# A change to a kernel

A Trainium2 kernel in raw Bass. Each change is traced through the code before it is run; then its result is given, and at the end why.

## The inputs

From the reference program:

~~~python
kernel_name = 'mk_recurrent_d4_jaxref_r8_2ce68c'
~~~

The reference program's inputs, by name, type and shape:

~~~text
L0_attn_x: float32 [8, 512, 128]
L0_attn_w_disp: float32 [128, 256]
L0_attn_b_disp: float32 [256]
L0_attn_w_val: float32 [128, 128]
L0_attn_b_val: float32 [128]
L0_attn_rel_pos_emb: float32 [32, 16]
L0_attn_w_state: float32 [16, 16]
L0_attn_b_state: float32 [16]
L0_attn_w_strain: float32 [16, 16]
L0_attn_b_strain: float32 [16]
L0_attn_w_state_i: float32 [16, 16]
L0_attn_w_state_j: float32 [16, 16]
L0_attn_w_pos: float32 [16, 16]
L0_attn_w_bond_out: float32 [16, 1]
L0_attn_b_bond_out: float32 [1]
L0_attn_w_damage: float32 [16, 16]
L0_attn_b_damage: float32 [16]
L0_attn_w_damage_out: float32 [16, 1]
L0_attn_b_damage_out: float32 [1]
L0_attn_w_cproj: float32 [128, 128]
L0_attn_b_cproj: float32 [128]
L0_ffn_router_w: float32 [8, 128]
L0_ffn_lora_down: float32 [8, 16, 128]
L0_ffn_lora_up: float32 [8, 128, 16]
L1_attn_w_lqkv: float32 [64, 192]
L1_attn_b_lqkv: float32 [192]
L1_attn_w_gqkv: float32 [64, 192]
L1_attn_b_gqkv: float32 [192]
L1_attn_w_comp: float32 [512, 128]
L1_attn_b_comp: float32 [128]
L1_attn_w_lproj: float32 [64, 64]
L1_attn_b_lproj: float32 [64]
L1_attn_w_gproj: float32 [64, 64]
L1_attn_b_gproj: float32 [64]
L1_attn_w_gate: float32 [128, 2]
L1_attn_b_gate: float32 [2]
L1_ffn_rw1: float32 [128, 512]
L1_ffn_rb1: float32 [512]
L1_ffn_rw2: float32 [512, 8]
L1_ffn_rb2: float32 [8]
L1_ffn_W1: float32 [8, 128, 512]
L1_ffn_b1: float32 [8, 512]
L1_ffn_W2: float32 [8, 512, 128]
L1_ffn_b2: float32 [8, 128]
L2_attn_W_qkv: float32 [384, 128]
L2_attn_W_out: float32 [128, 128]
L2_attn_b_out: float32 [128]
L2_ffn_gate_w: float32 [16, 128]
L2_ffn_w1: float32 [16, 64, 128]
L2_ffn_w3: float32 [16, 64, 128]
L2_ffn_w2: float32 [16, 128, 64]
L2_ffn_sw1: float32 [64, 128]
L2_ffn_sw3: float32 [64, 128]
L2_ffn_sw2: float32 [128, 64]
L3_attn_Wq: float32 [16, 128, 8]
L3_attn_bq: float32 [16, 8]
L3_attn_Wk: float32 [16, 128, 8]
L3_attn_bk: float32 [16, 8]
L3_attn_Wv: float32 [16, 128, 8]
L3_attn_bv: float32 [16, 8]
L3_attn_Wo: float32 [16, 8, 128]
L3_attn_bo: float32 [16, 128]
L3_attn_gate: float32 [16]
L3_ffn_gate_w: float32 [64, 128]
L3_ffn_gate_bias: float32 [64]
L3_ffn_We_gate: float32 [64, 128, 64]
L3_ffn_We_up: float32 [64, 128, 64]
L3_ffn_We_down: float32 [64, 64, 128]
L3_ffn_Ws_gate: float32 [128, 64]
L3_ffn_Ws_up: float32 [128, 64]
L3_ffn_Ws_down: float32 [64, 128]
~~~

## The kernel

This version passes the check below. Parts that the changes do not touch are left out, as marked.

~~~python
from contextlib import ExitStack
import numpy as np
import concourse.bass as bass
from concourse import mybir
B, T, C = 8, 512, 128
P = 128
NT = T // P
NH, HD, BD, HOR = 16, 8, 16, 32
FF, E1 = 512, 8
NF = FF // P
E2, K2 = 16, 4
E3, G3, TG3, K3 = 64, 8, 4, 8
R1 = 4
LN_EPS = 1e-5
LD = C // 2
NEG, GONE = -1e30, -3e38
HI3 = 2.5
BAND = P + HOR
PAD = HOR
# ... lines 20 to 25 stand in the diff
ACT = mybir.ActivationFunctionType
AX = mybir.AxisListType
def shape_constants():
    p = np.arange(P)
    col = lambda n: np.arange(n)[None]
    c = {}
    c["ident"] = np.eye(P)
# ... lines 33 to 51 left out
    at, where = 0, {}
    for k, v in c.items():
        where[k] = (at, at + v.shape[1])
        at += v.shape[1]
# ... lines 56 to 71 stand in the diff
    "z_stored2": 16, "z_stored3": 16,
}
PROLOGUE = ["w_consts", "w_nat", "w_small", "w_late", "scratch_zero", "nat_zero", "zero_ready", "pool_pro", "wt_ready",
            "wt_out", "pro_mm", "rd16", "act_pro", "dve_pro"]
FINAL = ["fin_w", "fin_n", "fin_sqrt", "fin_dve", "fin_fac", "fin_mm", "fin_w2", "fin_in0", "fin_in1", "fin_used0",
         "fin_used1", "fin_out0", "fin_out1", "fin_y", "fin_c"]
def at(name, b, n):
    return b * PER[name] + n
def s1_items(c):
    nt = c["n"] // P
    step = 1 if c["causal"] else 2
    return [(n, list(range(j, j + step))) for n in range(c["nh"]) for j in range(0, nt, step)]
def s2_items(c):
    return [(g, i, pr) for g in range(c["nh"] // 4) for i in range(c["n"] // P) for pr in range(2)]
ATTN = {"0": None, "L": dict(nh=8, n=T, causal=True), "G": dict(nh=8, n=P, causal=True), "A": dict(nh=16, n=T, causal=False)}
def tagged(name, tag, b, n):
    before = 0
    for t, c in ATTN.items():
        if t == tag:
            break
        if t == "G" and name in ("stacked", "q_out", "k_out"):
            continue
        if c is None:
            before += 1 if name in ("os", "den", "on", "proj") else 0
        else:
            before += {"qk_ps": 2, "qk": 2, "s1": len(s1_items(c)), "max": len(s1_items(c)), "s2": len(s2_items(c)),
                       "p": len(s2_items(c)), "pv": len(s2_items(c)) // 2, "stacked": 96,
                       "nm_in": 48, "on": 1, "q_out": 48, "k_out": 80}.get(name, 1)
    return at(name, b, before + n)
def paired(name, l, b, n):
    each = 1 if name in ("sc_ps", "cb", "ct_ps", "ct") else E2 // 2 + 1
    return at(name, b, n + (each if l == 3 else 0))
def build(nc, a, out):
# ... lines 105 to 107 left out
    with ctx:
        def sb(name, shape, dt=FP32):
            return ctx.enter_context(nc.sbuf_tensor(name, shape, dt))
        S = {}
        for name in list(PER) + PROLOGUE + FINAL:
            S[name] = ctx.enter_context(nc.semaphore(name))
        def wait_alone(e, value):
            e.lower_val(value)
            e.wait_ge(S["nat_zero"], 1)
        stage_no = iter(range(1000))
        def stage_turn(e, b):
            r = e.alloc_register(f"turn{next(stage_no)}")
            e.reg_mov(r, b)
            v = e.snap(r)
            e.free_register(r)
            return v
        e_dram = nc.dram_tensor("e_scratch", (P, 4, T + HOR), FP32).ap()
        z_dram = nc.dram_tensor("band_scratch", (NT, NH, P, BAND), FP32).ap()
        q_dram = nc.dram_tensor("q_scratch", (NH, 3, HD, T), BF16).ap()
# ... lines 127 to 132 stand in the diff
        n_dram = nc.dram_tensor("norm_scratch", (2, 8, B, T), FP32).ap()
        CN = sb("consts", [P, NC])
        cn = lambda k: CN[:, where[k][0]:where[k][1]]
        ident = cn("ident")
        identb = sb("identb", [P, P], BF16)
        maskb = sb("maskb", [P, 2, P], BF16)
        hot64b = sb("hot64b", [P, 64], BF16)
        hot16b = sb("hot16b", [48, 16], BF16)
        WT = sb("WT", [P, 36, P])
# ... lines 142 to 159 left out
        wqkv1 = sb("wqkv1", [LD, 2, 3 * LD])
        wcomp = sb("wcomp", [P, R1, LD])
        ROWS = sb("ROWS", [P, 128 + 128 + 64 + 64 + 256 + 2 + 128 + 128 + 64 + 64 + 64])
        rc = {}
# ... lines 164 to 185 left out
        XT = sb("XT", [P, T])
# ... lines 187 to 192 left out
        U = sb("U", [P, RING * 4 * T])
# ... lines 194 to 196 left out
        UB = U[:, :].bitcast(BF16)
        QS = UB[:, 0:NH * T].rearrange("p (n t) -> p n t", n=NH)
        KS = UB[:, NH * T:2 * NH * T].rearrange("p (n t) -> p n t", n=NH)
        wslot = [U[:, s + 2 * FF * i:s + 2 * FF * (i + 1)].rearrange("p (k f) -> p k f", k=2)
                 for s in (NH * T // 4, 3 * NH * T // 4, NH * T) for i in range(2)][0:WSLOTS]
        QSG, KSG = [UB[:, (2 * RING - 1) * 2 * T * 2 + 8 * P * i:(2 * RING - 1) * 2 * T * 2 + 8 * P * (i + 1)]
                    .rearrange("p (n t) -> p n t", n=8) for i in range(2)]
        nat = U[:, 0:NTILE * P].rearrange("p (k c) -> p k c", k=NTILE)
        D = sb("D", [P, 8 * T + 256])
# ... lines 206 to 211 left out
        RC = D[:, 4 * T:6 * T].rearrange("p (h t) -> p h t", h=2)
        PT = D[:, 0:8 * T].rearrange("p (s q t) -> p s q t", s=4, q=2)
        HB = D[:, 0:8 * T].rearrange("p (s f t) -> p s f t", s=2, f=NF)
        DT = sb("DT", [P, 2, PAD + T])
        PP = sb("PP", [P, 2, PAD + T])
        EP = sb("EP", [P, 2, PAD + T])
        QE = sb("QE", [P, 2, T])
        OS = QE
        VP = sb("VP", [P, NT, NH, 32])
        MX = sb("MX", [P, NT, NH])
        LO = sb("LO", [P, NT, C])
        HT = LO[:, :, :].rearrange("p j c -> p (j c)")
        MT = HT[0:16, :]
# ... lines 225 to 230 left out
        GT = sb("GT", [P, NT, 64])
        GS = sb("GS", [P, NT, 8])
        GM = sb("GM", [P, NT, 8])
        SM = sb("SM", [P, NT])
# ... lines 235 to 237 left out
        SPL = D[:, 0:3 * T].bitcast(BF16).rearrange("p (a k t) -> p a k t", a=2, k=3)
        NMF = sb("NMF", [P, NT, NH])
        NM = sb("NM", [P, NT, 3 * NH], BF16)
        NMT = sb("NMT", [3 * NH, T], BF16)
        CGT = sb("CGT", [LD, P])
        GO = sb("GO", [P, LD])
        PR = sb("PR", [P, NT, 2])
        SCT = EP[0:E1, 0, PAD:]
        KV = D[:, 0:NT * 2 * C].rearrange("p (j k c) -> p j k c", j=NT, k=2)
        KVT = D[:, 1024:1024 + C]
# ... lines 248 to 253 stand in the diff
        AV = PP[:, :, PAD:]
        PSall = ctx.enter_context(nc.psum_tensor("PS", [P, 8, T], FP32))
        PS = lambda k: PSall[:, k, :]
        PSB = lambda k: PSall[:, k, :].bitcast(BF16)
        loaded = {}
        def sp_prologue(e):
            def load(dst, src, name):
                e.dma_start(dst, src, allow_slow_non_contiguous=True).then_inc(S[name], 16)
# ... lines 262 to 429 left out
        bcol = lambda k: WT[:, T_B, k:k + 1]
# ... lines 431 to 446 left out
            e.tensor_tensor(RS[:, :], VE[:, :], half[:, :], ALU.pow).then_inc(S["rstd"], 1)
# ... lines 448 to 461 left out
        def damage_add(e, i):
            g, u, h, c, _ = item(i)
            src = EP[:, h, :]
# ... lines 465 to 468 left out
        def pe_l0(e, b):
# ... lines 470 to 490 left out
            for i in range(32):
                g, u, h, c, kind = item(i)
                bank = g % 2 + 4 * kind
                if c == 0 and g >= 2:
                    e.wait_ge(S["logit_out"], at("logit_out", b, 2 * (g - 2) + kind + 1))
# ... lines 496 to 501 left out
            e.wait_ge(S["logit"], at("logit", b, 1))
            for j in range(NT):
                for h in range(2):
                    for u in range(2):
                        last = e.transpose(PS(j)[:, 256 * h + 128 * u:256 * h + 128 * u + P], BS[:, 2 * u + h, P * j:P * j + P], ident)
                last.then_inc(S["logit_t"], 1)
            for j in range(NT):
                e.wait_ge(S["lmax"], at("lmax", b, j + 1))
                last = e.transpose(PS(4)[0:NH, P * j:P * j + P], MX[:, j, :], ident)
# ... lines 511 to 523 stand in the diff
                e.wait_ge(S[f"band{j}"], at(f"band{j}", b, 16))
                for h in range(2):
                    for r in range(2):
                        for q in range(4):
# ... lines 528 to 530 left out
                last.then_inc(S["band_used"], 1)
            pe_heads_out(e, b, "0", 2, T, WCP, PS(0), C)
        def pe_heads_out(e, b, tag, nh, n, w, dst, width):
# ... lines 534 to 537 left out
            last.then_inc(S["den"], 1)
# ... lines 539 to 549 left out
        def act_l0(e, b):
            b = stage_turn(e, b)
            for h in range(2):
                e.wait_ge(S["disp_ps"], at("disp_ps", b, h + 1))
                e.activation(DT[:, h, PAD:], PS(4 + h), ACT.Identity, bias=bcol(36 + h)).then_inc(S["disp"], 1)
            for h in range(2):
                e.wait_ge(S["dam_ps"], at("dam_ps", b, h + 1))
                e.activation(EP[:, h, PAD:], PS(2 + h), ACT.Copy).then_inc(S["dam"], 1)
            for i in range(32):
                if i == 2:
                    for h in range(2):
                        e.wait_ge(S["state_ps"], at("state_ps", b, h + 1))
                        e.activation(stT[:, h, :], PS(4 + h), ACT.Identity, bias=BVC[:, 0:1]).then_inc(S["state"], 1)
                    for h in range(2):
                        e.wait_ge(S["p_ps"], at("p_ps", b, h + 1))
                        e.activation(PP[:, h, PAD:], PS(2 + h), ACT.Copy).then_inc(S["p_sb"], 1)
                if i in POOL_ITEMS:
                    e.wait_ge(S["pre_pool"], at("pre_pool", b, POOL_ITEMS.index(i) + 1))
# ... lines 568 to 570 left out
            e.wait_ge(S["logit_out"], at("logit_out", b, 8))
            e.activation(D[:, 4 * T:8 * T], D[:, 4 * T:8 * T], ACT.Tanh, bias=SC1[:, 1:2], scale=0.5).then_inc(S["damage"], 1)
            e.wait_ge(S["shifted"], at("shifted", b, 1))
# ... lines 574 to 580 stand in the diff
            e.wait_ge(S["band_used"], at("band_used", b, 4))
            e.activation(OS[:, :, :], PSall[:, 4:6, :], ACT.Copy).then_inc(S["os"], 1)
        def pool_l0(e, b):
            b = stage_turn(e, b)
            wait_alone(e, at("disp", b, 2))
            e.wait_ge(S["disp"], at("disp", b, 2))
            e.memset(D[:, 0:4 * (T + PAD)].rearrange("p (k t) -> p k t", k=4)[:, :, 0:PAD], 0.0).then_inc(S["wsum"], 1)
            src = DT
            for k, (sh, dst) in enumerate(((1, WA), (2, WB), (4, WA), (8, WB), (16, WA))):
                e.wait_ge(S["wsum"], at("wsum", b, k + 1))
                e.tensor_tensor(dst[:, :, PAD:], src[:, :, PAD:], src[:, :, PAD - sh:PAD - sh + T], ALU.add).then_inc(S["wsum"], 1)
                src = dst
            e.wait_ge(S["wsum"], at("wsum", b, 6))
            e.tensor_tensor(WA[:, :, PAD:2 * PAD], WA[:, :, PAD:2 * PAD], cn("count_fix").unsqueeze(1).broadcast_to([P, 2, PAD]), ALU.mult).then_inc(S["wsum"], 1)
            for n, i in enumerate(POOL_ITEMS):
                if n == 0:
                    e.wait_ge(S["qe"], at("qe", b, 1))
                    e.wait_ge(S["dam"], at("dam", b, 2))
# ... lines 599 to 601 left out
        def dve_l0(e, b, step):
            b = stage_turn(e, b)
            e.wait_ge(S["val_ps"], at("val_ps", b, 1))
            for r in range(2):
                v = VP[:, :, :, :].rearrange("p j (m r) c -> p j m r c", r=2)[:, :, :, r, 16 * r:16 * r + 8]
                for j in range(NT):
                    ps = PS(6)[:, P * j:P * j + P].rearrange("p (m r c) -> p m r c", r=2, c=HD)[:, :, r, :]
                    bv = rc["b_val"].rearrange("p (m r c) -> p m r c", r=2, c=HD)[:, :, r, :]
# ... lines 610 to 612 left out
            e.tensor_scalar(QE[:, :, :], EP[:, :, PAD:], -1.0, BVC[:, 2:3], ALU.mult, ALU.add).then_inc(S["qe"], 1)
# ... lines 614 to 630 left out
            def logit_out(g, kind):
                e.wait_ge(S["act_used"], at("act_used", b, 8 * g + 4 * kind + 4))
                if kind == 0:
                    e.tensor_copy(DS[:, g, :], PS(g % 2)).then_inc(S["logit_out"], 1)
                else:
                    e.tensor_scalar(BS[:, g, :], PS(4 + g % 2), SC1[:, 3:4], None, ALU.add).then_inc(S["logit_out"], 1)
            own = [i for i in range(32) if i not in POOL_ITEMS]
            for i in own:
                if i == 4:
                    e.wait_ge(S["wsum"], at("wsum", b, 7))
                    e.scalar_tensor_tensor(out=MM, in0=WA[:, :, PAD:], scalar=1.0 / HOR, in1=DT[:, :, PAD:], op0=ALU.mult, op1=ALU.subtract).then_inc(S["wmean"], 1)
                dve_item(i)
                for g in range(4):
                    for kind in range(2):
                        due = 8 * g + 4 * kind + 3 + 3
                        if i >= due and (g, kind) == (done // 2, done % 2):
                            if g == 0 and kind == 0:
                                e.wait_ge(S["state_ps"], at("state_ps", b, 2))
                            logit_out(g, kind)
                            done += 1
            while done < 8:
                logit_out(done // 2, done % 2)
                done += 1
            e.wait_ge(S["damage"], at("damage", b, 1))
            step(e.scalar_tensor_tensor(out=D[:, 0:4 * T], in0=D[:, 4 * T:8 * T], scalar=-5.0, in1=D[:, 0:4 * T], op0=ALU.mult, op1=ALU.add))
            e.tensor_tensor(BS[:, :, 0:HOR], BS[:, :, 0:HOR], cn("edge").rearrange("p (g t) -> p g t", g=4), ALU.add).then_inc(S["logit"], 1)
            for j in range(NT):
                e.wait_ge(S["logit_t"], at("logit_t", b, j + 1))
# ... lines 659 to 665 stand in the diff
            dve_f0(e, b, step)
            dve_heads_out(e, b, "0", 2, T, step)
            e.wait_ge(S["proj"], tagged("proj", "0", b, 1))
            e.tensor_tensor(SB[:, :, :], PS(0).rearrange("p (j c) -> p j c", j=NT), rc["b_cproj"].unsqueeze(1).broadcast_to([P, NT, C]), ALU.add).then_inc(S["s0"], 1)
            e.wait_ge(S["s0"], at("s0", b, 1))
        def sp_l0(e, b):
            b = stage_turn(e, b)
            e.wait_ge(S["lexp"], at("lexp", b, 1))
            e.dma_start(e_dram[:, :, 0:T], BS).then_inc(S["e_stored"], 16)
            e.wait_ge(S["e_stored"], at("e_stored", b, 16))
            for u in range(2):
                for h in range(2):
                    g, row = 2 * u + h, 4 * (T + HOR)
                    src = bass.AP(e_dram.tensor, g * (T + HOR) + 16 * u, [[8 * row + 1, 16], [row, 8], [1, T]])
                    e.dma_start(DS[:, g, :], src).then_inc(S["skewed"], 16)
            for j in range(NT):
                e.wait_ge(S["by_key"], at("by_key", b, j + 1))
# ... lines 683 to 702 left out
            e.tensor_copy(GX[0:1, :].rearrange("p (e r) -> p e r", e=8), GT[0:1, 0, 0:8].unsqueeze(2).broadcast_to([1, 8, 16])).then_inc(S["f0_sb"], 1)
# ... lines 704 to 706 left out
            e.tensor_scalar(HT[:, :], PS(6), GC[:, 0:1], None, ALU.mult).then_inc(S["f0_sb"], 1)
# ... lines 708 to 714 left out
            e.tensor_tensor(DIF[0:p, 0:nt, 0:ne], SCO[0:p, 0:nt, 0:ne], M8[0:p, 0:nt, 0:1].broadcast_to([p, nt, ne]), ALU.subtract).then_inc(S["best_dif"], 1)
# ... lines 716 to 726 left out
        def act_topk(e, b, tag, p, nt, ne):
            b = stage_turn(e, b)
            e.wait_ge(S["best_dif"], at("best_dif", b, int(tag[1]) + 1))
            e.activation(DIF[0:p, 0:nt, 0:ne], DIF[0:p, 0:nt, 0:ne], ACT.Exp).then_inc(S["best_exp"], 1)
# ... lines 731 to 734 left out
        def act_gate(e, b, l):
            b = stage_turn(e, b)
            e.wait_ge(S["f"], at("f", b, l + 1))
            e.activation(GB[:, :, :], GB[:, :, :], ACT.Silu).then_inc(S["gate"], 1)
        def dve_update(e, b, l, step):
            b = stage_turn(e, b)
            e.wait_ge(S["gate"], at("gate", b, l + 1))
            step(e.tensor_tensor(SB[:, :, :], SB[:, :, :], GB[:, :, :], ALU.mult))
            e.tensor_tensor(X[:, :, :], X[:, :, :], SB[:, :, :], ALU.add).then_inc(S["x"], 1)
            e.wait_ge(S["x"], at("x", b, l + 1))
        def attn_shape(tag):
            stacks = dict(ATTN[tag] or {}, QS=QS, KS=KS, SPL=SPL, qd=q_dram, kd=k_dram, vh=0, banks=(0, 1, 2))
# ... lines 747 to 753 stand in the diff
        def pe_qkv(e, b, tag):
            b = stage_turn(e, b)
            c = attn_shape(tag)
            nh, n, nt, mr = c["nh"], c["n"], c["n"] // P, 8 * c["nh"]
            if tag == "G":
                e.lower_val(tagged("qk", "L", b, 2))
            wait_alone(e, at(c["src"][0], b, c["src"][1]))
            e.wait_ge(S[c["src"][0]], at(c["src"][0], b, c["src"][1]))
            if tag == "G":
                e.wait_ge(S["qk"], tagged("qk", "L", b, 2))
            bq, bk, bv = c["banks"]
            for k, bank in enumerate((bq, bk)):
                e.matmul(PS(bank)[0:mr, 0:n], c["w"][:, mr * k:mr * k + mr], c["xin"], start=True, stop=True).then_inc(S["qk_ps"], 1)
# ... lines 767 to 769 left out
        def pe_attn(e, b, tag, while_stacking=None, after_maxima=None):
            b = stage_turn(e, b)
            c = attn_shape(tag)
            QS, KS, vh = c["QS"], c["KS"], c["vh"]
# ... lines 774 to 860 left out
        def dve_qkv(e, b, tag, step):
# ... lines 862 to 869 left out
            e.tensor_tensor(part(2), f, part(1), ALU.subtract).then_inc(S["split"], 1)
            e.wait_ge(S["v_ps"], tagged("v_ps", tag, b, 1))
            for r in range(2):
                for j in range(nt):
                    v = VP[:, j, c["vh"]:c["vh"] + nh, :].rearrange("p (m r) c -> p m r c", r=2)[:, :, r, 16 * r:16 * r + 8]
                    ps = PS(c["banks"][2])[:, mr * j:mr * j + mr].rearrange("p (m r c) -> p m r c", r=2, c=HD)[:, :, r, :]
                    bv = c["bv"].rearrange("p (m r c) -> p m r c", r=2, c=HD)[:, :, r, :]
                    last = e.tensor_tensor(v, ps, bv, ALU.add)
            last.then_inc(S["v"], 1)
        def dve_attn(e, b, tag, step, while_stacking=None):
# ... lines 880 to 896 left out
            e.tensor_tensor(part(2), f, part(1), ALU.subtract).then_inc(S["nm"], 1)
# ... lines 898 to 904 left out
        def sp_stack(e, b, tag):
# ... lines 906 to 908 left out
            QS, KS, SPL, own = c["QS"], c["KS"], c["SPL"], "_g" if tag == "G" else ""
            q_out, k_out = ("split_out_g", "split_out_g") if tag == "G" else ("q_out", "k_out")
# ... lines 911 to 915 left out
                dst = bass.AP(c["qd"].tensor, k * HD * T, [[3 * HD * T, nh], [T, HD], [1, n]])
                e.dma_start(dst, SPL[0:mr, 0, k, 0:n]).then_inc(S[q_out], 16)
            for k in range(5):
                dst = bass.AP(c["kd"].tensor, k * HD * T, [[5 * HD * T, nh], [T, HD], [1, n]])
# ... lines 920 to 922 left out
                e.dma_start(QS[24 * r:24 * r + 24, 0:nh, 0:n], bass.AP(c["qd"].tensor, 0, [[T, 24], [3 * HD * T, nh], [1, n]])).then_inc(S[f"stacked{own}"], 16)
            e.wait_ge(S[k_out], at(k_out, b, 128) if tag == "G" else tagged(k_out, tag, b, 80))
            for r in range(3):
                e.dma_start(KS[24 * r:24 * r + 24, 0:nh, 0:n], bass.AP(c["kd"].tensor, r * HD * T, [[T, 24], [5 * HD * T, nh], [1, n]])).then_inc(S[f"stacked{own}"], 16)
# ... lines 927 to 933 left out
        def pool_l1(e, b):
# ... lines 935 to 937 left out
            e.memset(U[:, 0:NH * T].rearrange("p (k s) -> p k s", k=4)[:, 0::2, :], 0.0).then_inc(S["stack_zero"], 1)
            e.memset(QSG, 0.0).then_inc(S["stack_zero"], 1)
            e.memset(KSG, 0.0).then_inc(S["stack_zero"], 1)
        def pool_l3(e, b):
# ... lines 942 to 944 left out
            e.memset(U[:, 0:NH * T].rearrange("p (k s) -> p k s", k=4)[:, 1::2, :], 0.0).then_inc(S["stack_zero"], 1)
        def sp_l1(e, b):
            b = stage_turn(e, b)
            e.wait_ge(S["stack_zero"], at("stack_zero", b, 3))
            fill(e, KS, 1, 0, 8, T).then_inc(S["k_ones"], 16)
            fill(e, KSG, 1, 0, 8, P).then_inc(S["k_ones"], 16)
# ... lines 951 to 953 left out
                sp_w1(e, b, x)
            sp_maxima(e, b, "L")
            sp_maxima(e, b, "G")
# ... lines 957 to 969 stand in the diff
            e.wait_ge(S["sc1"], at("sc1", b, 1))
            for j in range(NT):
# ... lines 972 to 981 stand in the diff
            e.activation(SC8, PS(7)[0:E1, :], ACT.Identity, bias=rb2[:, :]).then_inc(S["sc1"], 1)
            act_topk(e, b, "g1", P, NT, E1)
        def dve_early1(e, b, step):
            dve_qkv(e, b, "G", step)
            e.wait_ge(S["f1_ps"], at("f1_ps", b, 2))
            step(e.tensor_copy(SCO[:, :, 0:E1], PS(3)[:, 0:NT * E1].rearrange("p (j n) -> p j n", j=NT)), alone=True)
            dve_topk(e, b, "g1", P, NT, E1, 2, step)
            e.tensor_copy(DIF[:, :, 0:E1], GT[:, :, 0:E1]).then_inc(S["g1"], 1)
        def pe_l1(e, b):
            b = stage_turn(e, b)
            pe_attn(e, b, "L", pe_early1)
            pe_heads_out(e, b, "L", 1, T, WLGP[:, 0:1, :], PS(0), LD)
# ... lines 994 to 1000 stand in the diff
        def act_l1(e, b):
            b = stage_turn(e, b)
            act_attn(e, b, "L", act_early1)
            act_attn(e, b, "G")
            e.wait_ge(S["mix_dif"], at("mix_dif", b, 1))
            e.activation(PR[:, :, 1], PR[:, :, 0], ACT.Tanh, scale=0.5).then_inc(S["mix_tanh"], 1)
        def dve_l1(e, b, step):
            b = stage_turn(e, b)
            dve_attn(e, b, "L", step, lambda e, b: dve_early1(e, b, step))
            e.wait_ge(S["proj"], tagged("proj", "L", b, 1))
# ... lines 1011 to 1020 stand in the diff
            e.wait_ge(S["mix_tanh"], at("mix_tanh", b, 1))
            step(e.tensor_scalar(PR[:, :, 0], PR[:, :, 1], 0.5, 0.5, ALU.mult, ALU.add))
            step(e.tensor_scalar(PR[:, :, 1], PR[:, :, 1], -0.5, 0.5, ALU.mult, ALU.add))
            for k in range(2):
                last = e.tensor_tensor(SB[:, :, LD * k:LD * k + LD], LO[:, :, LD * k:LD * k + LD], PR[:, :, k:k + 1].broadcast_to([P, NT, LD]), ALU.mult)
# ... lines 1026 to 1030 left out
        def sp_f1(e, b):
            b = stage_turn(e, b)
            for x in range(WSLOTS, E1):
                e.wait_ge(S["w1_used"], at("w1_used", b, x - WSLOTS + 1))
# ... lines 1035 to 1041 stand in the diff
                    if x > 0:
                        e.wait_ge(S["h1"], at("h1", b, NF * (x - 1) + f + 1))
                    e.matmul(PS(f), wslot[x % WSLOTS][:, 0, P * f:P * f + P], XT[:, :], start=True, stop=True).then_inc(S["h1_ps"], 1)
            def down(x):
                if x >= 2:
                    e.wait_ge(S["acc1"], at("acc1", b, x - 1))
                e.wait_ge(S["h1"], at("h1", b, NF * x + NF))
# ... lines 1049 to 1054 left out
            e.wait_ge(S["g1"], at("g1", b, 1))
            for j in range(NT):
                last = e.transpose(PS(4)[0:E1, P * j:P * j + P], GT[:, j, 0:E1], ident)
            last.then_inc(S["f1_ps"], 1)
            e.wait_ge(S["g1_row"], at("g1_row", b, 1))
# ... lines 1060 to 1118 left out
            e.tensor_copy(KV[:, :, 1, :], ps[:, :, 1, :]).then_inc(S["l2_sb"], 1)
            e.wait_ge(S["l2_ps"], at("l2_ps", b, 1))
            e.tensor_scalar(HT[:, :], PS(1), 0.0, EPS2, ALU.max, ALU.add).then_inc(S["l2_sb"], 1)
            e.wait_ge(S["l2_ps"], at("l2_ps", b, 3))
            e.tensor_copy(KVO[:, C:C + 1], PS(5)[:, 0:1])
            e.tensor_copy(KVT[:, :], PS(4)[:, 0:C]).then_inc(S["l2_sb"], 1)
            e.wait_ge(S["l2_ps"], at("l2_ps", b, 4))
            e.tensor_copy(KVO[:, 0:C], PS(6)[:, 0:C]).then_inc(S["l2_sb"], 1)
# ... lines 1127 to 1134 left out
        def ffn_shape(l):
            if l == 2:
                return dict(npair=E2 // 2, ne=E2,
                            up=lambda p: (WT[:, T_W1 + p, :], WT[:, T_W3 + p, :]), down=lambda p: WT[:, T_W2 + p, :],
                            shared=(WT[:, T_SW13, 0:64], WT[:, T_SW13, 64:128], WT[0:64, T_SW2, :]),
                            gate=WT[:, T_GATES, 8:24])
            return dict(npair=E3 // 2, ne=E3,
                        up=lambda p: (WG3[:, 2 * p:2 * p + 2, :].rearrange("p e f -> p (e f)"), WU3[:, 2 * p:2 * p + 2, :].rearrange("p e f -> p (e f)")),
                        down=lambda p: WD3[:, p, :], shared=(WS3[:, 0, :], WS3[:, 1, :], WSD3[:, :]), gate=WT[:, T_GATES, 24:88])
        def pe_scores(e, b, l):
            c = ffn_shape(l)
            ne = c["ne"]
            for j in range(NT):
                last = e.matmul(PS(7)[:, ne * j:ne * j + ne], XT[:, P * j:P * j + P], c["gate"], start=(j == 0), stop=(j == NT - 1), skip_group_check=True)
            last.then_inc(S["sc_ps"], 1)
        def pe_combine(e, b, l):
            wait_alone(e, paired("cb", l, b, 1))
            e.wait_ge(S["cb"], paired("cb", l, b, 1))
            for j in range(NT):
# ... lines 1154 to 1161 stand in the diff
            e.matmul(PS(7), cn("sel_den"), OS[:, h, :], start=True, stop=True).then_inc(S["den3"], 1)
        def pe_pairs(e, b, l):
            b = stage_turn(e, b)
            c = ffn_shape(l)
            npair, ne = c["npair"], c["ne"]
# ... lines 1167 to 1169 left out
            else:
                den3(e, b, 0)
            def up(p):
                k = 3 * (p % 2)
                m = P if p < npair else 64
                w1, w3 = c["up"](p) if p < npair else c["shared"][0:2]
# ... lines 1176 to 1196 stand in the diff
            def down(p):
                m = P if p < npair else 64
                w = c["down"](p) if p < npair else c["shared"][2]
                e.wait_ge(S["av"], paired("av", l, b, p + 1))
                for j in range(NT):
                    last = e.matmul(PS(6)[:, P * j:P * j + P], AV[0:m, p % 2, P * j:P * j + P], w,
                                    start=(p == 0 and j == 0), stop=(p == npair and j == NT - 1), skip_group_check=True)
                last.then_inc(S["down"], 1)
            if l == 3:
                e.wait_ge(S["w_late"], loaded["w_late"])
            up(0)
            for p in range(1, npair + 1):
                if l == 3 and p == 3:
# ... lines 1210 to 1219 stand in the diff
        def act_sig3(e, b):
            e.wait_ge(S["sc_ps"], paired("sc_ps", 3, b, 1))
            e.activation(SCO[:, :, :], PS(7)[:, 0:NT * E3].rearrange("p (j n) -> p j n", j=NT), ACT.Tanh, scale=0.5).then_inc(S["sig3"], 1)
        def act_combine(e, b, l):
            e.wait_ge(S["ct_ps"], paired("ct_ps", l, b, 1))
# ... lines 1225 to 1232 stand in the diff
            if l == 2:
                act_topk(e, b, "g2", P, NT, E2)
                act_combine(e, b, 2)
            for p in range(c["npair"] + 1):
                m = P if p < c["npair"] else 64
                e.wait_ge(S["u_ps"], paired("u_ps", l, b, p + 1))
                if p >= 2:
                    e.wait_ge(S["av"], paired("av", l, b, p - 1))
                e.activation(SL[0:m, p % 2, :], PS(3 * (p % 2))[0:m, :], ACT.Silu).then_inc(S["sl"], 1)
            act_gate(e, b, l)
        def dve_combine(e, b, l, step):
            ne = ffn_shape(l)["ne"]
            g, part = GT[:, :, 0:ne], lambda k: CB[:, :, ne * k:ne * k + ne]
            step(e.tensor_copy(part(0), g))
            step(e.tensor_tensor(g, g, part(0), ALU.subtract))
            step(e.tensor_copy(part(1), g))
            e.tensor_tensor(part(2), g, part(1), ALU.subtract).then_inc(S["cb"], 1)
        def dve_pairs(e, b, l, step):
            b = stage_turn(e, b)
            c = ffn_shape(l)
            npair, ne = c["npair"], c["ne"]
            if l == 2:
                e.wait_ge(S["sc_ps"], paired("sc_ps", 2, b, 1))
                step(e.tensor_copy(SCO[:, :, 0:ne], PS(7)[:, 0:NT * ne].rearrange("p (j n) -> p j n", j=NT)), alone=True)
                dve_topk(e, b, "g2", P, NT, ne, K2, step)
                dve_combine(e, b, 2, step)
            for p in range(npair + 1):
                k = 3 * (p % 2)
                m = P if p < npair else 64
                if l == 3 and p in (1, 4):
                    h = p // 4
                    e.wait_ge(S["den3"], at("den3", b, h + 1))
                    e.reciprocal(RC[:, h, :], PS(7)).then_inc(S["rc3"], 1)
                if l == 3 and p == 6:
# ... lines 1267 to 1283 stand in the diff
                    e.tensor_tensor(AV[0:m, p % 2, :], SL[0:m, p % 2, :], PS(k + 1)[0:m, :], ALU.mult).then_inc(S["av"], 1)
            e.wait_ge(S["down"], paired("down", l, b, npair + 1))
            e.tensor_copy(GB[:, :, :], PS(6).rearrange("p (j c) -> p j c", j=NT)).then_inc(S["f"], 1)
        def dve_gate3(e, b, step):
            b = stage_turn(e, b)
            e.wait_ge(S["sig3"], at("sig3", b, 1))
            step(e.tensor_scalar(SCO[:, :, :], SCO[:, :, :], 0.5, 0.5, ALU.mult, ALU.add))
            step(e.tensor_tensor(DIF[:, :, :], SCO[:, :, :], rc["gate_bias"].unsqueeze(1).broadcast_to([P, NT, E3]), ALU.add), alone=True)
# ... lines 1292 to 1314 left out
            step(e.tensor_scalar(MSK[:, :, :], RPL[:, :, :], GONE / 2, None, ALU.is_le))
            step(e.tensor_tensor(GT[:, :, :], SCO[:, :, :], MSK[:, :, :], ALU.mult))
            step(e.tensor_reduce(SM[:, :], GT[:, :, :], AX.X, ALU.add))
# ... lines 1318 to 1324 stand in the diff
        def dve_l3(e, b, step):
# ... lines 1326 to 1339 stand in the diff
            wait_alone(e, at("s3", b, 1))
            e.wait_ge(S["s3"], at("s3", b, 1))
            for h in range(2):
                e.dma_start(n_dram[h, :, b, :], F[32 * h:32 * h + 8, 0, :]).then_inc(S["n_saved"], 16)
        N2 = D[0:16, 0:B * T].rearrange("p (b t) -> p b t", b=B)
        O3 = [U[:, 1024 * i:1024 * i + 1024].rearrange("p (h t) -> p h t", h=2) for i in range(2)]
        X3 = [U[:, 2048 + 512 * i:2560 + 512 * i].rearrange("p (j c) -> p j c", j=NT) for i in range(2)]
        G3B = [U[:, 3072 + 512 * i:3584 + 512 * i].rearrange("p (j c) -> p j c", j=NT) for i in range(2)]
        Y3 = [U[:, 4096 + 512 * i:4608 + 512 * i].rearrange("p (j c) -> p j c", j=NT) for i in range(2)]
# ... lines 1349 to 1377 left out
            def step(ins):
                n[0] += 1
                ins.then_inc(S["fin_dve"], 1)
                e.wait_ge(S["fin_dve"], n[0])
# ... lines 1382 to 1419 left out
        def _(e):
            sp_prologue(e)
            with e.Fori(0, B) as b:
# ... lines 1423 to 1430 left out
                wait_alone(e, at("gate", b, 4))
                e.wait_ge(S["gate"], at("gate", b, 4))
                e.dma_start(g_dram[b], GB[:, :, :]).then_inc(S["g_saved"], 16)
# ... lines 1434 to 1437 left out
        def _(e):
            pool_prologue(e)
            ready(e)
            with e.Fori(0, B) as b:
                pool_norm(e, b, 0)
                pool_l0(e, b)
                pool_norm(e, b, 1)
                pool_l1(e, b)
# ... lines 1446 to 1451 stand in the diff
            act_late_loads(e)
            ready(e)
            with e.Fori(0, B) as b:
# ... lines 1455 to 1471 left out
                def step(ins, alone=False):
                    count[0] += 1
                    ins.then_inc(S["dve"], 1)
                    if alone:
                        wait_alone(e, at("dve", b, count[0]))
                    e.wait_ge(S["dve"], at("dve", b, count[0]))
# ... lines 1478 to 1522 left out
~~~

## The check

Each version is built for the chip and then run in the instruction-level simulator with its race detector on. The run must end, and the outputs must be finite and agree with the reference within bounds. A version can fail by a data race, a semaphore race, a deadlock, NaN or inf, wrong values, a read of memory that it has not written, or a refusal by the build. The simulator fills memory that was never written with NaN and refuses most reads of bytes that still belong to an earlier tile.

## Change 1, to the kernel above

~~~diff
--- before.py
+++ after.py
@@ -20,6 +20,7 @@
 TERMS = 9 * HD
 RING = 5
 WSLOTS = 5
+GWS = 4
 FP32 = mybir.dt.float32
 BF16 = mybir.dt.bfloat16
 ALU = mybir.AluOpType
@@ -56,16 +57,16 @@
     return np.concatenate([np.asarray(v, np.float32) for v in c.values()], 1), where
 PER = {
     "acc1": 7, "act": 32, "act_used": 32, "av": 42, "band0": 16, "band1": 16, "band2": 16, "band3": 16,
-    "band_used": 4, "best_dif": 3, "best_exp": 3, "by_key": 4, "cb": 2, "cg_ps": 1, "cgt": 1, "ct": 2, "ct_ps": 2,
-    "dam": 2, "dam_ps": 2, "damage": 1, "den": 3, "den3": 2, "disp": 2, "disp_ps": 2, "down": 42, "dve": 138,
-    "e_stored": 16, "exp_t": 4, "f": 4, "f0_ps": 4, "f0_sb": 2, "f1_ps": 4, "g1": 1, "g1_row": 1, "g_saved": 16,
-    "gate": 4, "go": 1, "go_all": 1, "go_seen": 1, "h1": 32, "h1_ps": 32, "k_ones": 48, "k_out": 160, "l2_ps": 5,
-    "l2_sb": 4, "lexp": 1, "lmax": 4, "lmax_b": 2, "lmax_row": 1, "lmax_t": 1, "lo": 1, "logit": 1, "logit_out": 8,
-    "logit_t": 4, "max": 72, "mix_dif": 1, "mix_tanh": 1, "n3_ps": 1, "n_saved": 32, "nm": 3, "nm_in": 144,
+    "band_used": 4, "best_dif": 3, "best_exp": 3, "by_key": 4, "cb": 2, "ct": 2, "ct_ps": 2,
+    "dam": 2, "dam_ps": 2, "damage": 1, "den": 3, "den3": 3, "disp": 2, "disp_ps": 2, "down": 42, "dve": 138,
+    "e_stored": 16, "f": 4, "f0_ps": 4, "f0_sb": 2, "f1_ps": 4, "gated": 32, "gw_out": 16, **{f"gw_in{i}": 128 for i in range(4)}, "g1": 1, "g1_row": 1, "g_saved": 16,
+    "gate": 4, "go_all": 1, "h1": 32, "h1_ps": 32, "k_ones": 48, "k_out": 160, "l2_ps": 5,
+    "l2_sb": 4, "lexp": 1, "lmax": 4, "lmax_row": 1, "lmax_t": 3, "lo": 3, "logit": 1, "logit_out": 8,
+    "logit_t": 8, "max": 72, "mix_dif": 1, "mix_tanh": 1, "n_saved": 32, "nm": 3, "nm_in": 144,
     "nm_t": 3, "nmt": 3, "o2": 1, "o_saved": 16, "on": 4, "os": 4, "p": 52, "p_ps": 2, "p_sb": 2, "pre_dve": 24,
-    "pre_pool": 8, "proj": 3, "pv": 26, "q_out": 96, "q_ps": 2, "q_zero": 16, "qe": 1, "qk": 6, "qk_ps": 6, "r": 4,
-    "r_ps": 4, "rc3": 2, "rstd": 4, "s0": 1, "s1": 72, "s2": 52, "s3": 1, "sc1": 1, "sc_ps": 2, "shifted": 1,
-    "sig3": 1, "skewed": 64, "sl": 42, "split": 3, "split_out_g": 128, "sq3": 1, "stack_zero": 4, "stacked": 192,
+    "pre_pool": 8, "proj": 3, "pv": 26, "q_out": 96, "q_ps": 2, "q_zero": 16, "qe": 1, "qk": 6, "qk_ps": 6, "r": 5,
+    "r_ps": 5, "rc3": 3, "rstd": 4, "s0": 1, "s1": 72, "s2": 52, "s3": 1, "sc1": 1, "sc_ps": 2, "shifted": 1,
+    "sig3": 1, "skewed": 64, "sl": 42, "split": 3, "split_out_g": 128, "stack_zero": 4, "stacked": 192,
     "stacked_g": 96, "state": 2, "state_ps": 2, "u_ps": 42, "v": 3, "v_ps": 3, "val": 1, "val_ps": 1, "var": 4,
     "w1_in0": 64, "w1_in1": 64, "w1_in2": 64, "w1_in3": 32, "w1_in4": 32, "w1_used": 8, "w_ps": 42, "wmean": 1,
     "wsum": 7, "x": 3, "x_in": 16, "x_saved": 16, "xn": 4, "xt": 4, "xt_ps": 4, "z_stored0": 16, "z_stored1": 16,
@@ -127,6 +128,7 @@
         k_dram = nc.dram_tensor("k_scratch", (NH, 5, HD, T), BF16).ap()
         qg_dram = nc.dram_tensor("qg_scratch", (NH // 2, 3, HD, T), BF16).ap()
         kg_dram = nc.dram_tensor("kg_scratch", (NH // 2, 5, HD, T), BF16).ap()
+        gw_dram = nc.dram_tensor("gates_scratch", (E3, T), FP32).ap()
         x_dram = nc.dram_tensor("x_scratch", (B, P, NT, C), FP32).ap()
         g_dram = nc.dram_tensor("g_scratch", (B, P, NT, C), FP32).ap()
         o_dram = nc.dram_tensor("o_scratch", (B, P, 2, T), FP32).ap()
@@ -248,6 +250,8 @@
         KVO = D[:, 1280:1280 + C + 1]
         CB = U[:, NH * T:NH * T + NT * 96].bitcast(BF16).rearrange("p (j n) -> p j n", j=NT)
         CT = U[:, NH * T + T:NH * T + 2 * T].bitcast(BF16).rearrange("p (k t) -> p k t", k=2)
+        CT3 = U[0:E3, NH * T:NH * T + T]
+        GW = [U[:, 2 * T * i:2 * T * i + 2 * T].rearrange("p (k t) -> p k t", k=2) for i in range(GWS)]
         SPLG = PP[:, 0, PAD:PAD + 3 * P].bitcast(BF16).rearrange("p (a k t) -> p a k t", a=2, k=3)
         SC8 = GB[0:E1, :, :].rearrange("p j c -> p (j c)")
         SL = DT[:, :, PAD:]
@@ -511,13 +515,13 @@
             last.then_inc(S["lmax_t"], 1)
             e.wait_ge(S["lmax_row"], at("lmax_row", b, 1))
             for h in range(2):
-                e.matmul(PS(6 + h), cn(f"sel_head{h}")[0:NH, :], MT[:, :], start=True, stop=True).then_inc(S["lmax_b"], 1)
+                e.matmul(PS(6 + h), cn(f"sel_head{h}")[0:NH, :], MT[:, :], start=True, stop=True).then_inc(S["lmax_t"], 1)
             e.wait_ge(S["skewed"], at("skewed", b, 64))
             for j in range(NT):
                 for h in range(2):
                     for u in range(2):
                         last = e.transpose(PS(j)[:, 256 * h + 128 * u:256 * h + 128 * u + P], DS[:, 2 * u + h, P * j:P * j + P], ident)
-                last.then_inc(S["exp_t"], 1)
+                last.then_inc(S["logit_t"], 1)
             pe_f0(e, b)
             for j in range(NT):
                 w = min(BAND, T - P * j)
@@ -574,7 +578,7 @@
             e.activation(D[:, 0:4 * T], D[:, 0:4 * T], ACT.Exp).then_inc(S["lexp"], 1)
             e.wait_ge(S["e_stored"], at("e_stored", b, 16))
             for j in range(NT):
-                e.wait_ge(S["exp_t"], at("exp_t", b, j + 1))
+                e.wait_ge(S["logit_t"], at("logit_t", b, NT + j + 1))
                 src = PS(j).rearrange("p (h o n) -> p h n o", h=2, o=HOR)
                 e.activation(WBT[:, j, :, :].rearrange("p (h n) o -> p h n o", h=2), src, ACT.Copy).then_inc(S["by_key"], 1)
             act_f0(e, b)
@@ -659,7 +663,7 @@
                 e.tensor_reduce(MX[:, j, :].rearrange("p (h n) -> p h n", h=2), PS(j).rearrange("p (h o n) -> p h n o", h=2, o=HOR), AX.X, ALU.max).then_inc(S["lmax"], 1)
             e.wait_ge(S["lmax_t"], at("lmax_t", b, 1))
             e.tensor_copy(MT[:, :], PS(4)[0:NH, :]).then_inc(S["lmax_row"], 1)
-            e.wait_ge(S["lmax_b"], at("lmax_b", b, 2))
+            e.wait_ge(S["lmax_t"], at("lmax_t", b, 3))
             for u in range(2):
                 last = e.tensor_tensor(BS[:, 2 * u:2 * u + 2, :], BS[:, 2 * u:2 * u + 2, :], PSall[:, 6:8, :], ALU.subtract)
             last.then_inc(S["shifted"], 1)
@@ -747,7 +751,7 @@
             if tag == "L":
                 return dict(stacks, w=wqkv1[:, 0, :], xin=XT[0:LD, :], src=("xt", 2), bc=(40, 41), bv=rc["bvl"])
             if tag == "G":
-                return dict(stacks, QS=QSG, KS=KSG, SPL=SPLG, qd=qg_dram, kd=kg_dram, vh=8, banks=(7, 0, 1), w=wqkv1[:, 1, :], xin=CGT[:, :], src=("cgt", 1), bc=(42, 43), bv=rc["bvg"])
+                return dict(stacks, QS=QSG, KS=KSG, SPL=SPLG, qd=qg_dram, kd=kg_dram, vh=8, banks=(7, 0, 1), w=wqkv1[:, 1, :], xin=CGT[:, :], src=("r", 1), bc=(42, 43), bv=rc["bvg"])
             return dict(stacks, w=wqkv3[:, :, :, :].rearrange("p a h k -> p (a h k)"), xin=XT[:, :], src=("xt", 4), bc=(38, 39), bv=rc["bv"])
         SCALE = float(HD) ** -0.5
         KTYPES = (0, 1, 2, 0, 1)
@@ -957,13 +961,13 @@
         def pe_early1(e, b):
             for r in range(R1):
                 last = e.matmul(PS(7)[0:LD, 0:P], wcomp[:, r, :], XT[:, :].rearrange("p (t r) -> p t r", r=R1)[:, :, r], start=(r == 0), stop=(r == R1 - 1))
-            last.then_inc(S["cg_ps"], 1)
+            last.then_inc(S["r_ps"], 1)
             for f in range(NF):
                 e.matmul(PS(3 + f), rw1[:, P * f:P * f + P], XT[:, :], start=True, stop=True).then_inc(S["r_ps"], 1)
             pe_qkv(e, b, "G")
             e.wait_ge(S["qk"], tagged("qk", "G", b, 1))
             for f in range(NF):
-                e.wait_ge(S["r"], at("r", b, f + 1))
+                e.wait_ge(S["r"], at("r", b, f + 2))
                 last = e.matmul(PS(7)[0:E1, :], rw2[:, f, :], HB[:, 1, f, :], start=(f == 0), stop=(f == NF - 1))
             last.then_inc(S["f1_ps"], 1)
             wait_alone(e, at("sc1", b, 1))
@@ -972,10 +976,10 @@
                 last = e.transpose(PS(3)[:, E1 * j:E1 * j + E1], SC8[:, P * j:P * j + P], ident[0:E1, 0:E1])
             last.then_inc(S["f1_ps"], 1)
         def act_early1(e, b):
-            e.wait_ge(S["cg_ps"], at("cg_ps", b, 1))
-            e.activation(CGT[:, :], PS(7)[0:LD, 0:P], ACT.Identity, bias=bcol(44)[0:LD, :]).then_inc(S["cgt"], 1)
+            e.wait_ge(S["r_ps"], at("r_ps", b, 1))
+            e.activation(CGT[:, :], PS(7)[0:LD, 0:P], ACT.Identity, bias=bcol(44)[0:LD, :]).then_inc(S["r"], 1)
             for f in range(NF):
-                e.wait_ge(S["r_ps"], at("r_ps", b, f + 1))
+                e.wait_ge(S["r_ps"], at("r_ps", b, f + 2))
                 e.activation(HB[:, 1, f, :], PS(3 + f), ACT.Relu, bias=bcol(32 + f)).then_inc(S["r"], 1)
             act_qkv(e, b, "G")
             e.wait_ge(S["f1_ps"], at("f1_ps", b, 1))
@@ -994,7 +998,7 @@
             e.wait_ge(S["lo"], at("lo", b, 1))
             pe_attn(e, b, "G")
             pe_heads_out(e, b, "G", 1, P, WLGP[:, 1:2, :], PS(0), LD)
-            e.wait_ge(S["go"], at("go", b, 1))
+            e.wait_ge(S["lo"], at("lo", b, 2))
             for j in range(NT):
                 last = e.matmul(PS(1)[:, LD * j:LD * j + LD], cn("expand4")[:, P * j:P * j + P], GO[:, :], start=(j == 0), stop=(j == NT - 1), skip_group_check=True)
             last.then_inc(S["go_all"], 1)
@@ -1011,10 +1015,10 @@
             e.tensor_tensor(LO[:, :, 0:LD], PS(0)[:, 0:NT * LD].rearrange("p (j c) -> p j c", j=NT), rc["b_lproj"].unsqueeze(1).broadcast_to([P, NT, LD]), ALU.add).then_inc(S["lo"], 1)
             dve_attn(e, b, "G", step)
             e.wait_ge(S["proj"], tagged("proj", "G", b, 1))
-            e.tensor_tensor(GO[:, :], PS(0)[:, 0:LD], rc["b_gproj"], ALU.add).then_inc(S["go"], 1)
+            e.tensor_tensor(GO[:, :], PS(0)[:, 0:LD], rc["b_gproj"], ALU.add).then_inc(S["lo"], 1)
             e.wait_ge(S["go_all"], at("go_all", b, 1))
-            e.tensor_copy(LO[:, :, LD:C], PS(1)[:, 0:NT * LD].rearrange("p (j c) -> p j c", j=NT)).then_inc(S["go_seen"], 1)
-            e.wait_ge(S["go_seen"], at("go_seen", b, 1))
+            e.tensor_copy(LO[:, :, LD:C], PS(1)[:, 0:NT * LD].rearrange("p (j c) -> p j c", j=NT)).then_inc(S["lo"], 1)
+            e.wait_ge(S["lo"], at("lo", b, 3))
             step(e.tensor_tensor(SB[:, :, :], LO[:, :, :], WDIF[:, 0:C].unsqueeze(1).broadcast_to([P, NT, C]), ALU.mult))
             step(e.tensor_reduce(SM[:, :], SB[:, :, :], AX.X, ALU.add))
             e.tensor_scalar(PR[:, :, 0], SM[:, :], WDIF[:, C:C + 1], None, ALU.add).then_inc(S["mix_dif"], 1)
@@ -1035,7 +1039,7 @@
                 sp_w1(e, b, x)
         def pe_f1(e, b):
             b = stage_turn(e, b)
-            e.wait_ge(S["go_seen"], at("go_seen", b, 1))
+            e.wait_ge(S["lo"], at("lo", b, 3))
             def up(x):
                 e.wait_ge(S[f"w1_in{x % WSLOTS}"], at(f"w1_in{x % WSLOTS}", b, 32 * (x // WSLOTS) + 32))
                 for f in range(NF):
@@ -1154,8 +1158,7 @@
                 if l == 2:
                     last = e.transpose(PSB(7)[0:48, P * j:P * j + P], CB[:, j, 0:48], identb[:, :])
                 else:
-                    e.transpose(PSB(7)[:, P * j:P * j + P], CB[:, j, 0:128], identb[:, :])
-                    last = e.transpose(PSB(7)[0:64, T + P * j:T + P * j + P], CB[:, j, 128:192], identb[:, :])
+                    last = e.transpose(PS(7)[0:E3, P * j:P * j + P], GT[:, j, :], ident)
             last.then_inc(S["ct_ps"], 1)
         def den3(e, b, h):
             e.wait_ge(S["os"], tagged("os", "A", b, 1))
@@ -1176,21 +1179,19 @@
                 if p >= 2:
                     e.wait_ge(S["av"], paired("av", l, b, p - 1))
                 e.matmul(PS(k)[0:m, :], w1, XT[:, :], start=True, stop=True).then_inc(S["u_ps"], 1)
+                if l == 3:
+                    e.matmul(PS(k + 1)[0:m, :], w3, XT[:, :], start=True, stop=True).then_inc(S["w_ps"], 1)
+                    return
                 e.matmul(PS(k + 1)[0:m, :], w3, XT[:, :], start=True, stop=True)
                 if p == 0:
-                    if l == 2:
-                        pe_combine(e, b, 2)
+                    pe_combine(e, b, 2)
                     wait_alone(e, paired("ct", l, b, 1))
                     e.wait_ge(S["ct"], paired("ct", l, b, 1))
                 if p < npair:
                     for x in range(2):
                         o = PS(k + 2)[64 * x:64 * x + 64, :]
                         ex = 2 * p + x
-                        if l == 2:
-                            last = e.matmul(o, hot16b[:, ex:ex + 1].broadcast_to([48, 64]), CT[0:48, 0, :], start=True, stop=True)
-                        else:
-                            e.matmul(o, hot64b[:, ex:ex + 1].broadcast_to([P, 64]), CT[:, 0, :], start=True, stop=False)
-                            last = e.matmul(o, hot64b[0:64, ex:ex + 1].broadcast_to([64, 64]), CT[0:64, 1, :], start=False, stop=True)
+                        last = e.matmul(o, hot16b[:, ex:ex + 1].broadcast_to([48, 64]), CT[0:48, 0, :], start=True, stop=True)
                     last.then_inc(S["w_ps"], 1)
                 else:
                     e.matmul(PS(k + 2)[0:1, 0:1], one1[0:1, :], one1[0:1, :], start=True, stop=True).then_inc(S["w_ps"], 1)
@@ -1210,10 +1211,10 @@
                     e.wait_ge(S["rc3"], at("rc3", b, 1))
                     den3(e, b, 1)
                 if l == 3 and p == 8:
-                    e.wait_ge(S["sq3"], at("sq3", b, 1))
+                    e.wait_ge(S["rc3"], at("rc3", b, 3))
                     for h in range(2):
                         last = e.matmul(PS(7)[32 * h:32 * h + 8, :], cn("sum_group"), RC[:, h, :], start=True, stop=True)
-                    last.then_inc(S["n3_ps"], 1)
+                    last.then_inc(S["den3"], 1)
                 up(p)
                 down(p - 1)
             down(npair)
@@ -1225,8 +1226,7 @@
             if l == 2:
                 e.activation(CT[0:48, 0, :], PSB(7)[0:48, 0:T], ACT.Copy).then_inc(S["ct"], 1)
             else:
-                e.activation(CT[:, 0, :], PSB(7)[:, 0:T], ACT.Copy)
-                e.activation(CT[0:64, 1, :], PSB(7)[0:64, T:2 * T], ACT.Copy).then_inc(S["ct"], 1)
+                e.activation(CT3, PS(7)[0:E3, :], ACT.Copy).then_inc(S["ct"], 1)
         def act_pairs(e, b, l):
             b = stage_turn(e, b)
             c = ffn_shape(l)
@@ -1267,17 +1267,22 @@
                     e.wait_ge(S["rc3"], at("rc3", b, 2))
                     e.tensor_tensor(OS[:, :, :], OS[:, :, :], RC, ALU.mult).then_inc(S["on"], 1)
                     e.wait_ge(S["on"], tagged("on", "A", b, 1))
-                    e.tensor_tensor(RC, OS[:, :, :], OS[:, :, :], ALU.mult).then_inc(S["sq3"], 1)
+                    e.tensor_tensor(RC, OS[:, :, :], OS[:, :, :], ALU.mult).then_inc(S["rc3"], 1)
                 if l == 3 and p == 10:
-                    e.wait_ge(S["n3_ps"], at("n3_ps", b, 1))
+                    e.wait_ge(S["den3"], at("den3", b, 3))
                     for h in range(2):
                         last = e.tensor_copy(F[32 * h:32 * h + 8, 0, :], PS(7)[32 * h:32 * h + 8, :])
                     last.then_inc(S["s3"], 1)
-                e.wait_ge(S["sl"], paired("sl", l, b, p + 1))
+                if l == 3 and p < npair:
+                    e.wait_ge(S["gated"], at("gated", b, p + 1))
+                else:
+                    e.wait_ge(S["sl"], paired("sl", l, b, p + 1))
                 e.wait_ge(S["w_ps"], paired("w_ps", l, b, p + 1))
                 if p >= 2:
                     e.wait_ge(S["down"], paired("down", l, b, p - 1))
-                if p < npair:
+                if p < npair and l == 3:
+                    e.tensor_tensor(AV[:, p % 2, :], SL[:, p % 2, :], PS(k + 1), ALU.mult).then_inc(S["av"], 1)
+                elif p < npair:
                     step(e.tensor_tensor(SL[:, p % 2, :], SL[:, p % 2, :], PS(k + 1), ALU.mult))
                     e.tensor_tensor(AV[:, p % 2, :], SL[:, p % 2, :], PS(k + 2), ALU.mult).then_inc(S["av"], 1)
                 else:
@@ -1318,7 +1323,25 @@
             step(e.tensor_scalar(SM[:, :], SM[:, :], 1e-20, None, ALU.add))
             step(e.reciprocal(SM[:, :], SM[:, :]))
             step(e.tensor_scalar(SM[:, :], SM[:, :], HI3, None, ALU.mult))
-            step(e.tensor_tensor(GT[:, :, :], GT[:, :, :], SM[:, :].unsqueeze(2).broadcast_to([P, NT, E3]), ALU.mult))
+            e.tensor_tensor(GT[:, :, :], GT[:, :, :], SM[:, :].unsqueeze(2).broadcast_to([P, NT, E3]), ALU.mult).then_inc(S["cb"], 1)
+        def pool_pairs3(e, b):
+            b = stage_turn(e, b)
+            for p in range(E3 // 2):
+                e.wait_ge(S["sl"], paired("sl", 3, b, p + 1))
+                if p % 2 == 0:
+                    e.wait_ge(S[f"gw_in{p // 2 % GWS}"], at(f"gw_in{p // 2 % GWS}", b, 32 * (p // 2 // GWS) + 32))
+                e.tensor_tensor(SL[:, p % 2, :], SL[:, p % 2, :], GW[p // 2 % GWS][:, p % 2, :], ALU.mult).then_inc(S["gated"], 1)
+        def sp_gates3(e, b):
+            b = stage_turn(e, b)
+            e.wait_ge(S["pv"], tagged("pv", "A", b, len(s2_items(ATTN["A"])) // 2))
+            wait_alone(e, at("gw_out", b, 16))
+            e.wait_ge(S["gw_out"], at("gw_out", b, 16))
+            for q in range(E3 // 4):
+                if q >= GWS:
+                    e.wait_ge(S["gated"], at("gated", b, 2 * (q - GWS) + 2))
+                for x in range(2):
+                    src = bass.AP(gw_dram.tensor, (4 * q + x) * T, [[0, 64], [2 * T, 2], [1, T]])
+                    e.dma_start(GW[q % GWS][64 * x:64 * x + 64, :, :], src).then_inc(S[f"gw_in{q % GWS}"], 16)
         def pe_l3(e, b):
             b = stage_turn(e, b)
             pe_attn(e, b, "A", lambda e, b: pe_scores(e, b, 3), lambda e, b: pe_combine(e, b, 3))
@@ -1326,14 +1349,16 @@
             b = stage_turn(e, b)
             def gate(e, b):
                 dve_gate3(e, b, step)
-                dve_combine(e, b, 3, step)
             dve_attn(e, b, "A", step, gate)
         def sp_l3(e, b):
             b = stage_turn(e, b)
             e.wait_ge(S["stack_zero"], at("stack_zero", b, 4))
             fill(e, KS, 1, 8, 16, T).then_inc(S["k_ones"], 16)
             sp_stack(e, b, "A")
+            e.wait_ge(S["ct"], paired("ct", 3, b, 1))
+            e.dma_start(gw_dram, CT3).then_inc(S["gw_out"], 16)
             sp_maxima(e, b, "A")
+            sp_gates3(e, b)
             wait_alone(e, tagged("on", "A", b, 1))
             e.wait_ge(S["on"], tagged("on", "A", b, 1))
             e.dma_start(o_dram[b], OS[:, :, :]).then_inc(S["o_saved"], 16)
@@ -1446,6 +1471,7 @@
                 pool_l3(e, b)
                 pool_norm(e, b, 2)
                 pool_norm(e, b, 3)
+                pool_pairs3(e, b)
         @block.scalar
         def _(e):
             act_prologue(e)
~~~

### Trace

1. Hunks in order.
   - Constants: `GWS = 4`.
   - `PER`: drops cg_ps, cgt, exp_t, go, go_seen, lmax_b, n3_ps, sq3; adds gated 32, gw_out 16, gw_in0..3 128; raises den3, lmax_t, lo, rc3 to 3, logit_t to 8, r and r_ps to 5. `"dve": 138` stands on both sides.
   - Memory: `gw_dram` (64, 512); `CT3` in U; `GW`, four slots in U.
   - Layer 0: lmax_b into lmax_t, exp_t into logit_t.
   - Layer 1: cg_ps into r_ps, cgt into r, go and go_seen into lo.
   - Layer 3 combine: fp32 transpose of GT into bank 7, copied to CT3.
   - `up` for l = 3: two matmuls and an early return.
   - `dve_pairs`: sq3 into rc3, n3_ps into den3; for l = 3 one multiply per pair.
   - `dve_gate3`: the last `step` becomes a `cb` increment; `dve_combine(e, b, 3, step)` goes.
   - New `pool_pairs3` and `sp_gates3`, called from the Pool and SP streams.

2. Layer 0 merges. Could the lmax_t wait for 1 be met by a head matmul? Both increments are on TensorE, whose matmuls complete in program order by the Trainium skill's TensorE page, and the head matmuls follow the wait on `lmax_row`, which itself follows lmax_t 1. Values are 1, 2, 3, and the DVE waits for 3. logit_t takes 1..4 from BS and 5..8 from DS; ACT waits `NT + j + 1`, that is 5..8. Totals 3 and 8 agree with `PER`.

3. Layer 1 merges. r_ps: compress 1, router 2..5, with ACT waiting 1 then `f + 2` = 2..5. r: CGT 1, HB 2..5; `pe_qkv` for G waits ("r", 1), and PE then waits 2..5. Only ACT increments r, only PE increments r_ps. lo: local 1, GO 2, spread 3, all on the DVE with waits between through `proj` and `go_all`. `pe_f1` waits 3. These close.

4. rc3 and den3. The DVE increments rc3 at p = 1, 4 and 6; PE waits 1, then 3 at p = 8. PE increments den3 at the start, at p = 3 and at p = 8; the DVE waits 1, 2, 3. Does PE at p = 8 wait for something behind itself? The DVE's p = 6 multiply needs down up to 4, which PE issues by p = 5. No cycle there.

5. Space and overlap of GW. Slot i spans U columns 1024i to 1024i + 1023, so 0..4095, the floats under QS (16 × 512 bf16). `sp_gates3` waits for pv: A has 32 s2 items, so 16 pv, the last of them after the last matmuls that need QS. CT3 at 8192..8703 lies after KS (4096..8191). The layer-2 CB shares it, but its transposes come earlier. On reuse, for q = 4 SP waits gated 2, after pairs 0 and 1, which read slot 0; for q = 15 it waits gated 24, after pairs 22 and 23, which read slot 3. Ordered.

6. GW contents. The source offset for half x and k is row 4q + x + 2k. Pair p = 2q + k needs experts 2p + x = 4q + 2k + x. Equal. Each slot gets two DMAs of 16 per use, four uses, 128; Pool waits 32·(p//2//4) + 32, which is 32 for p = 0, 96 for p = 16, 128 for p = 30. SP starts use n + 1 of a slot only after `gated` shows use n was waited on, so counts of different uses do not mix. Every partition 0..63 and 64..127 is written.

7. Pool operands: SL is DT and GW is U, both SBUF; PSUM is not touched. `sl` orders the SL read after Silu, `gated` orders the DVE read after the product, `av` holds back ACT's next write of that half. For p = 32 the DVE takes `sl` 33 and the shared path. w_ps for l = 3 is 33 and for l = 2 is 9, sum 42.

8. Could SP's new wait on `ct` before `sp_maxima` form a cycle? PE issues the combine as the `after_maxima` hook; where ACT calls `act_combine` for layer 3 is left out, as is the hook's place in `pe_attn`. This cannot be settled from the printed lines.

9. gw_dram: the store waits `ct`, the loads wait gw_out 16. The transpose [128, 64] to [64, 128] in fp32 into bank 7 is legal, 512 columns, one bank. `cb` stays at 2 (layer 2, layer 3), and the removed `step` on GT is replaced by that increment for PE's read.

10. The `dve` count. `step` does `ins.then_inc(S["dve"], 1)` and `e.wait_ge(S["dve"], at("dve", b, count[0]))`, with `at` = b·138 + n. The body is traced once inside `Fori(0, B)`, so each iteration must add exactly 138 for the waits to hold. How many steps does the change remove?
    - The last multiply in `dve_gate3`: 1.
    - `dve_combine` for layer 3: three `step` calls, 3.
    - `step(e.tensor_tensor(SL..., PS(k + 1)...))` for l = 3, p = 0..31: 32. The new branch increments `av` only.
   
    That is 36 fewer. No hunk adds a `step`; the replaced waits (`lo`, `rc3`) were not steps before either.

11. Is 138 perhaps slack? A wait of b·138 + n in the passing version is reached in iteration b only if each earlier iteration added at least 138; fewer would stop the DVE at b = 1, more would let later waits pass early. So 138 is the passing version's count unless left-out lines at the end of the DVE body top the semaphore up. After the change an iteration adds 102.

12. Running it: in iteration 0 the waits are 1..102 and hold. In iteration 1 the first step raises dve to 103 and waits for 139. Only the DVE's own later steps would raise it, and they stand behind that wait. The DVE stops; PE, ACT, Pool and SP then stop too.

13. Forecast: new memory accesses and merged semaphores close on the printed lines; the `ct` wait before `sp_maxima` is open only through left-out lines. The unchanged 138 against 36 removed steps is certain on every schedule from the second batch on, unless a left-out line makes up the difference. The expected first failure is a hang of the DVE at its first `step` with b = 1.

Verdict before the run: it deadlocks (chance of passing: 27 in 100).

### Result

The version deadlocked.

~~~text
DeadlockException: Deadlock detected!
simulate(): machine quiescent with 19 timeline(s) still parked — deadlock:
  core 0 I-140: parked on SemWait { wait: SyncWait { sync_type: semaphore, id: 146, ant_name: Some("lexp"), wait_mode: sem_ge_reg, wait_value: None, wait_reg: Some("SP_tmp_137") }, receive_overhead_ns: 0 }
  core 0 I-2097: parked on SemWait { wait: SyncWait { sync_type: semaphore, id: 123, ant_name: Some("dve"), wait_mode: sem_ge_reg, wait_value: None, wait_reg: Some("DVE_tmp_2093") }, receive_overhead_ns: 7 }
  core 0 I-4002: parked on SemWait { wait: SyncWait { sync_type: semaphore, id: 218, ant_name: Some("xn"), wait_mode: sem_ge_reg, wait_value: None, wait_reg: Some("PE_tmp_3999") }, receive_overhead_ns: 29 }
  core 0 I-610: parked on SemWait { wait: SyncWait { sync_type: semaphore, id: 205, ant_name: Some("var"), wait_mode: sem_ge_reg, wait_value: None, wait_reg: Some("Pool_tmp_607") }, receive_overhead_ns: 35 }
[cut]
~~~

## Trying a fix

Step 10 found it: 36 `step` calls went while `"dve": 138` stayed. The message's I-2097 is the DVE parked on `dve`; Pool on `var`, PE on `xn` and SP on `lexp` fit step 12's second batch. `PER` has to hold 138 - 36 = 102.

~~~diff
--- before.py
+++ after.py
@@ -59,5 +59,5 @@
     "acc1": 7, "act": 32, "act_used": 32, "av": 42, "band0": 16, "band1": 16, "band2": 16, "band3": 16,
     "band_used": 4, "best_dif": 3, "best_exp": 3, "by_key": 4, "cb": 2, "ct": 2, "ct_ps": 2,
-    "dam": 2, "dam_ps": 2, "damage": 1, "den": 3, "den3": 3, "disp": 2, "disp_ps": 2, "down": 42, "dve": 138,
+    "dam": 2, "dam_ps": 2, "damage": 1, "den": 3, "den3": 3, "disp": 2, "disp_ps": 2, "down": 42, "dve": 102,
     "e_stored": 16, "f": 4, "f0_ps": 4, "f0_sb": 2, "f1_ps": 4, "gated": 32, "gw_out": 16, **{f"gw_in{i}": 128 for i in range(4)}, "g1": 1, "g1_row": 1, "g_saved": 16,
     "gate": 4, "go_all": 1, "h1": 32, "h1_ps": 32, "k_ones": 48, "k_out": 160, "l2_ps": 5,
~~~

With 102 per batch, the first wait of batch 1 is for 103, which its own `step` supplies, and later batches stay aligned. The other printed counts, such as `gated` 32 and `gw_in` 128, match their increments. SP parked on `lexp` suggests batch 0 left layer 3, so the `ct` wait is likely sound. The risk is a cross-batch race over `GW` or `CT3` in left-out lines that the hang hid; it weighs little. Chance of passing: 90 in 100.

The patched version passed the check.

The pass confirms the stride of 102. The patch, which was not run on a chip, cures the fault: it adds no wait, gives up no overlap and keeps the whole change. The try's thought that the `ct` wait is likely sound rested on left-out lines; the run bears it out for the simulator, and no race over `GW` or `CT3` showed. The printed lines show no other place that needs mending.

## Why change 1 failed

`at` returns `b * PER[name] + n`, so `PER["dve"]` must equal the increments that one trip of `e.Fori(0, B)` adds. Before the change 138 matched the steps. A chip would be harmed too (not run): the code's wait cannot be met, and the Trainium skill's "Debugging Trainium Hangs" lists unsatisfiable semaphore waits as a cause.

The trace in hindsight. The forecast was right. Steps 10 and 12 decided it, and the patched version's pass confirms the count.

The printed rows show PE on `xn`, Pool on `var` and SP on `lexp`; the message is cut, so it does not show a stop of ACT.

Step 11's doubt about left-out lines that "top the semaphore up" is settled: none makes up the 36, since the version with 102 passes. Step 8's doubt about `ct` before `sp_maxima` rested on left-out lines; the patched version keeps that order, so it does not deadlock in the simulator.

To carry over. When a change adds or removes increments of a semaphore (here `step` calls) in a loop whose waits on it use a per-trip stride such as `b * PER[name] + n`, recount the increments of one trip and compare them with the constant. Trace the second trip, since the waits of the first, with `b` at 0, do not depend on the stride.
